# A change to a kernel

A Trainium2 kernel in raw Bass. Each change is traced through the code before it is run; then its result is given, and at the end why.

## The inputs

The reference program's inputs, by name, type and shape:

~~~text
L0_attn_x: float32 [16, 256, 128]
L0_attn_W_q: float32 [128, 1024]
L0_attn_W_k: float32 [128, 1024]
L0_attn_W_v: float32 [128, 1024]
L0_attn_W_o: float32 [1024, 128]
L0_ffn_router_w: float32 [128, 8]
L0_ffn_router_b: float32 [8]
L0_ffn_W1: float32 [8, 128, 64]
L0_ffn_b1: float32 [8, 64]
L0_ffn_W2: float32 [8, 64, 128]
L0_ffn_b2: float32 [8, 128]
L1_attn_W_qkv: float32 [128, 384]
L1_attn_b_qkv: float32 [384]
L1_attn_W_out: float32 [128, 128]
L1_attn_b_out: float32 [128]
L1_attn_rel_emb_k: float32 [129, 8]
L1_attn_rel_emb_v: float32 [129, 8]
L1_ffn_router_w: float32 [128, 8]
L1_ffn_w0_kernel: float32 [8, 128, 688]
L1_ffn_w1_kernel: float32 [8, 128, 688]
L1_ffn_wo_kernel: float32 [8, 688, 128]
~~~

## The kernel

This version passes the check below. Parts that the changes do not touch are left out, as marked.

~~~python
import concourse.bass as bass
from concourse import mybir
from contextlib import ExitStack
F32 = mybir.dt.float32
BF16 = mybir.dt.bfloat16
U32 = mybir.dt.uint32
I32 = mybir.dt.int32
ALU = mybir.AluOpType
ACT = mybir.ActivationFunctionType
AX = mybir.AxisListType
P = 128
B, T, D = 16, 256, 128
NT = B * T // P
TPG = 4
NG = NT // TPG
# ... lines 16 to 19 left out
E = 8
# ... lines 21 to 23 left out
class Pool:
# ... lines 25 to 31 left out
    def sb(self, name, shape, dt=F32):
        return self.ctx.enter_context(self.nc.sbuf_tensor(name, shape, dt))
    def ps(self, name, shape=(P, 512), dt=F32):
        return self.ctx.enter_context(self.nc.psum_tensor(name, list(shape), dt))
    def sem(self, name):
        return self.ctx.enter_context(self.nc.semaphore(name))
class Steps:
    def __init__(self, sem, base=0):
        self.sem, self.base, self.n = sem, base, 0
    def value(self):
        self.n += 1
        return self.base + self.n
def up(n):
    return max(n, 0) if isinstance(n, int) else n
# ... lines 46 to 49 left out
def constants(nc, ident, mask, iota_e, ltri, ones_bf, group_base, one, load, loaded):
    with Pool(nc) as m:
# ... lines 52 to 54 left out
        with nc.Block() as block:
# ... lines 56 to 60 left out
            def _(pool):
# ... lines 62 to 66 left out
                nc.gpsimd.iota(io[:, :], pattern=[[1, E]], base=0, channel_multiplier=0).then_inc(cs, 1)
                nc.gpsimd.iota(io_g[:, :], pattern=[[CAP, NG], [0, TPG]], base=0, channel_multiplier=0).then_inc(cs, 1)
                pool.wait_ge(cs, 7)
                nc.gpsimd.tensor_copy(group_base[:, :], io_g[:, :]).then_inc(cs, 1)
                nc.gpsimd.affine_select(out=ident[:, :], in_=ident[:, :], compare_op=ALU.not_equal, fill=1.0,
                                        base=0, pattern=[[-1, P]], channel_multiplier=1).then_inc(cs, 1)
                nc.gpsimd.affine_select(out=mask[:, 0:T], in_=mask[:, 0:T], compare_op=ALU.is_ge, fill=0.0,
                                        base=0, pattern=[[1, T]], channel_multiplier=-1).then_inc(cs, 1)
                nc.gpsimd.affine_select(out=mask[:, T:T + P], in_=mask[:, T:T + P], compare_op=ALU.is_ge, fill=0.0,
                                        base=0, pattern=[[1, P]], channel_multiplier=-1).then_inc(cs, 1)
                nc.gpsimd.affine_select(out=ltri[:, :], in_=ltri[:, :], compare_op=ALU.is_gt, fill=0.0,
                                        base=0, pattern=[[1, P]], channel_multiplier=-1).then_inc(cs, 1)
                nc.gpsimd.tensor_copy(iota_e[:, :], io[:, :]).then_inc(cs, 1)
                pool.wait_ge(cs, 13)
def norm_stage(nc, x_all, xn_all, xnT_all, ident, router, logits, tag, loaded=None, loads=0):
    with Pool(nc) as m:
# ... lines 83 to 88 left out
        ps_t = [m.ps(f"{tag}ps_t{i}") for i in range(2)]
        ps_l = [m.ps(f"{tag}ps_l{i}", (P, TPG, E)) for i in range(2)]
# ... lines 91 to 100 left out
        with nc.Block() as block:
            @block.vector
            def _(v):
# ... lines 104 to 115 left out
                done(nc.vector.tensor_tensor(rstd[:, :], mean[:, :], mean[:, :], ALU.mult))
                done(nc.vector.tensor_scalar(rstd[:, :], rstd[:, :], 0.25, EPS, ALU.mult, ALU.add))
                done(nc.vector.tensor_tensor(mean[:, :], stats[:, :, 2], stats[:, :, 5], ALU.add))
                done(nc.vector.tensor_scalar(mean[:, :], mean[:, :], 1.0 / D, None, ALU.mult))
                nc.vector.tensor_tensor(rstd[:, :], rstd[:, :], mean[:, :], ALU.add).then_inc(var_ready, 1)
                done(nc.vector.tensor_tensor(mean2[:, :], stats[:, :, 1], stats[:, :, 4], ALU.add))
                done(nc.vector.tensor_scalar(mean2[:, :], mean2[:, :], 0.5, None, ALU.mult))
                v.wait_ge(std_ready, 1)
                done(nc.vector.reciprocal(rstd[:, :], rstd[:, :]))
                def group(half):
                    g = half * 2
                    for i in range(2):
# ... lines 128 to 130 left out
                        for j in range(TPG):
                            t = (g + i) * TPG + j
                            ins = nc.vector.tensor_scalar(xn[i][:, j, :], x_all[:, bass.ds(t, 1), :],
                                                          mean2[:, bass.ds(t, 1)], rstd[:, bass.ds(t, 1)],
                                                          ALU.subtract, ALU.mult)
# ... lines 136 to 142 left out
            def _(a):
                a.wait_ge(var_ready, 1)
                nc.scalar.activation(rstd[:, :], rstd[:, :], ACT.Sqrt).then_inc(std_ready, 1)
                def group(half):
                    g = half * 2
# ... lines 148 to 154 left out
            def _(pe):
                if loaded is not None:
                    pe.wait_ge(loaded, 16 * loads)
                def group(half):
                    g = half * 2
# ... lines 160 to 173 left out
            def _(pool):
                def group(half):
                    g = half * 2
# ... lines 177 to 187 left out
def bc(ap, axis, n):
    shape = list(ap.shape)
    shape.insert(axis, n)
    return ap.unsqueeze(axis).to_broadcast(shape)
def top2_steps(nc, v, done, soft, iota_e, m, tag, exp_start, exp_done):
    shape = [P, NT, E]
    mx = m.sb(tag + "mx", [P, NT])
    done(nc.vector.reduce_max(mx[:, :], soft[:, :, :], AX.X))
    nc.vector.tensor_tensor(soft[:, :, :], soft[:, :, :], bc(mx[:, :], 2, E), ALU.subtract).then_inc(exp_start, 1)
    v.wait_ge(exp_done, 1)
    done(nc.vector.reduce_sum(mx[:, :], soft[:, :, :], AX.X))
    done(nc.vector.reciprocal(mx[:, :], mx[:, :]))
    done(nc.vector.tensor_tensor(soft[:, :, :], soft[:, :, :], bc(mx[:, :], 2, E), ALU.mult))
    picks = []
    rest = soft
    for k in range(2):
# ... lines 204 to 207 left out
        done(nc.vector.reduce_max(gate[:, :], rest[:, :, :], AX.X))
        done(nc.vector.tensor_tensor(hot[:, :, :], rest[:, :, :], bc(gate[:, :], 2, E), ALU.is_equal))
        done(nc.vector.tensor_scalar(cand[:, :, :], hot[:, :, :], -16.0, None, ALU.mult))
        done(nc.vector.tensor_tensor(cand[:, :, :], cand[:, :, :], bc(iota_e[:, :], 1, NT), ALU.add))
        done(nc.vector.tensor_reduce(idx[:, :], cand[:, :, :], AX.X, ALU.min))
        done(nc.vector.tensor_tensor(hot[:, :, :], cand[:, :, :], bc(idx[:, :], 2, E), ALU.is_equal))
        done(nc.vector.tensor_scalar(idx[:, :], idx[:, :], 16.0, None, ALU.add))
        picks.append((hot, idx, gate))
        if k == 0:
            rest = m.sb(tag + "rest", shape)
            done(nc.vector.tensor_tensor(cand[:, :, :], soft[:, :, :], hot[:, :, :], ALU.mult))
            done(nc.vector.tensor_tensor(rest[:, :, :], soft[:, :, :], cand[:, :, :], ALU.subtract))
    return picks
def ffn0_stage(nc, x_all, xnT_all, logits, router_b, W1, b1, W2, b2, ident, iota_e, attn_load, attn_loaded):
    with Pool(nc) as m:
# ... lines 223 to 233 left out
        ps_h = [m.ps(f"f0ps_h{i}") for i in range(FC0)]
        ps_w = [m.ps(f"f0ps_w{i}") for i in range(2)]
        ps_t = m.ps("f0ps_t")
        ps_y = m.ps("f0ps_y", (P, TPG, D))
# ... lines 238 to 251 left out
        with nc.Block() as block:
# ... lines 253 to 263 left out
            def _(v):
# ... lines 265 to 269 left out
                done(nc.vector.tensor_tensor(wt[:, :, :], logits[:, :, :], bc(rb[:, :], 1, NT), ALU.add))
# ... lines 271 to 273 left out
                done(nc.vector.tensor_tensor(g1[:, :], g1[:, :], den[:, :], ALU.mult))
                done(nc.vector.tensor_tensor(g2[:, :], g2[:, :], den[:, :], ALU.mult))
                done(nc.vector.tensor_tensor(hot1[:, :, :], hot1[:, :, :], bc(g1[:, :], 2, E), ALU.mult))
                done(nc.vector.tensor_tensor(hot2[:, :, :], hot2[:, :, :], bc(g2[:, :], 2, E), ALU.mult))
                nc.vector.tensor_tensor(wt[:, :, :], hot1[:, :, :], hot2[:, :, :], ALU.add).then_inc(wt_ready, 1)
                def group(g):
                    for c in range(FC0):
                        v.wait_ge(h_ready, g * FC0 + c + 1)
                        v.wait_ge(w_done, g * FC0 + c + 1)
                        nc.vector.tensor_tensor(hw[:, c, :], h[:, c, :], ps_w[c % 2][:, :], ALU.mult).then_inc(hw_ready, 1)
# ... lines 284 to 289 left out
            def _(a):
# ... lines 291 to 294 left out
                def group(g):
                    a.wait_ge(w_done, g * FC0)
                    nc.scalar.activation(wx[:, :, :, :], bc(wt[:, bass.ds(g * TPG, TPG), :], 3, FF0 // E), ACT.Copy).then_inc(wx_ready, 1)
# ... lines 298 to 305 left out
            def _(pe):
# ... lines 307 to 312 left out
                def group(g, last=False):
# ... lines 314 to 317 left out
                    for c in range(FC0):
                        if c >= 2:
                            pe.wait_ge(hw_ready, up(g * FC0 + c - 1))
# ... lines 321 to 338 left out
def attn0_stage(nc, x_all, xnT_all, w_in, w_out, loaded, mask, one, zeros, clear):
    HB = T + P
    with Pool(nc) as m:
# ... lines 342 to 349 left out
        ps_qk = m.ps("a0ps_qk", (P, 2, T))
        ps_v = m.ps("a0ps_v", (P, 2, P))
        ps_A = [m.ps(f"a0ps_A{i}") for i in range(2)]
        ps_M = [m.ps(f"a0ps_M{i}") for i in range(2)]
        ps_o = m.ps("a0ps_o")
        ps_y = m.ps("a0ps_y", (P, 2, D))
# ... lines 356 to 365 left out
        with nc.Block() as block:
# ... lines 367 to 372 left out
            def _(pool):
                def copy(dst, src):
                    return nc.gpsimd.tensor_tensor(dst, src, one[:, :].to_broadcast([P, P]) if len(dst.shape) == 2
                                                   else bc(one[:, :].to_broadcast([P, P]), 1, 2), ALU.mult)
# ... lines 377 to 388 left out
            def _(pe):
# ... lines 390 to 395 left out
                def scores(b, p):
                    pe.wait_ge(qk_ready, b * PAIRS + p + 1)
                    for h in range(2):
                        r = slice(h * DK, (h + 1) * DK)
# ... lines 400 to 415 left out
                def outputs(b, p):
                    pe.wait_ge(o_ready, b * PAIRS + p + 1)
                    pe.wait_ge(v_ready, b * PAIRS + p + 1)
                    rows = [slice(h * DK, (h + 1) * DK) for h in range(2)]
                    for h, r in enumerate(rows):
                        pe.wait_ge(M_ready, (b * PAIRS + p) * 2 + h + 1)
                        nc.tensor.matmul(ps_o[r, 0:T], vv[:, 0, r], MT[h][:, 0:T], start=True, stop=False)
                    for h, r in enumerate(rows):
# ... lines 424 to 479 left out
            def _(v):
                nc.vector.memset(zeros[:, :, :], 0.0).then_inc(zero_ready, 1)
                def batch(b):
                    with v.Fori(0, PAIRS) as p:
                        for h in range(2):
                            v.wait_ge(A_done, (b * PAIRS + p) * 2 + h + 1)
                            nc.vector.tensor_tensor(AT[h][:, :], ps_A[h][:, 0:HB], mask[:, :], ALU.mult).then_inc(A_ready, 1)
                        for h in range(2):
                            v.wait_ge(M_done, (b * PAIRS + p) * 2 + h + 1)
                            nc.vector.tensor_tensor(MT[h][:, :], ps_M[h][:, 0:HB], mask[:, :], ALU.mult).then_inc(M_ready, 1)
# ... lines 490 to 514 left out
def gate1_stage(nc, logits, iota_e, ltri, ones_bf, gates, slot_ids, send_ids, group_base):
    with Pool(nc) as m:
# ... lines 517 to 525 left out
        ps_p = [m.ps(f"g1ps_p{k}", (P, TPG, NG, E)) for k in range(2)]
# ... lines 527 to 531 left out
        with nc.Block() as block:
            @block.vector
            def _(v):
# ... lines 535 to 542 left out
                for k in range(2):
                    hot, idx, gate = picks[k]
                    v.wait_ge(place_done, k + 1)
                    done(nc.vector.tensor_copy(place[:, :, :].rearrange("p (g q) e -> p q g e", q=TPG), ps_p[k][:, :, :, :]))
                    done(nc.vector.tensor_scalar(kept[:, :, :], place[:, :, :], float(CAP), None, ALU.is_lt))
                    done(nc.vector.tensor_tensor(kept[:, :, :], kept[:, :, :], hot[:, :, :], ALU.mult))
                    if k == 0:
                        nc.vector.tensor_copy(keptb[:, :, :], kept[:, :, :]).then_inc(kept_ready, 1)
                    done(nc.vector.tensor_tensor(place[:, :, :], place[:, :, :], kept[:, :, :], ALU.mult))
                    done(nc.vector.reduce_sum(pos[:, :], place[:, :, :], AX.X))
                    done(nc.vector.reduce_sum(flat[:, :], kept[:, :, :], AX.X))
                    done(nc.vector.tensor_scalar(slot[:, :], idx[:, :], float(ET), None, ALU.mult))
                    done(nc.vector.tensor_tensor(slot[:, :], slot[:, :], pos[:, :], ALU.add))
                    done(nc.vector.tensor_tensor(slot[:, :], slot[:, :], group_base[:, :], ALU.add))
                    done(nc.vector.tensor_tensor(gates[:, k, :], gate[:, :], flat[:, :], ALU.mult))
                    done(nc.vector.tensor_tensor(pos[:, :], slot[:, :], flat[:, :], ALU.mult))
                    done(nc.vector.tensor_copy(slot_ids[:, k, :], pos[:, :]))
                    done(nc.vector.tensor_scalar(gone[:, :], flat[:, :], -DROPPED, DROPPED, ALU.mult, ALU.add))
# ... lines 561 to 568 left out
            def _(pe):
                def tiles(t, q):
                    return t[:, :, :].rearrange("p (g q) e -> p q g e", q=TPG)[:, q, :, :]
                for k in range(2):
# ... lines 573 to 575 left out
                    for q in range(TPG):
# ... lines 577 to 579 left out
                        for n, (w, src, r) in enumerate(terms):
                            ins = nc.tensor.matmul(ps_p[k][:, q, :, :], w[:, :], tiles(src, r),
                                                   start=(n == 0), stop=(n == len(terms) - 1))
                    ins.then_inc(place_done, 1)
def ffn1_stage(nc, w0_d, w1_d, wo_d, slots_dram, eo_dram, xn_all, send_ids, ident, x_all, b_out):
# ... lines 585 to 587 left out
    with Pool(nc) as m:
# ... lines 589 to 596 left out
        ps_t = [m.ps(f"f1ps_t{i}") for i in range(2)]
        ps_a = [m.ps(f"f1ps_a{i}") for i in range(2)]
        ps_b = [m.ps(f"f1ps_b{i}") for i in range(2)]
        ps_o = [m.ps(f"f1ps_o{i}", (P, GH, D)) for i in range(2)]
# ... lines 601 to 612 left out
        with nc.Block() as block:
            @block.sync
            def _(sp):
                def experts(half, r):
                    for i in range(2):
                        e = r * 2 + i
                        g = slice(half * GH, (half + 1) * GH)
                        sp.wait_ge(o_done, up(half * E + e - 1))
# ... lines 621 to 629 left out
            def _(pool):
                def experts(half, r):
                    for i in range(2):
                        e = r * 2 + i
                        pool.wait_ge(o_ready, half * E + e + 1)
                        pool.dma_start(eo_v[bass.ds(e, 1), :, half * GH:(half + 1) * GH, :], eo[i][:, :, :]).then_inc(stored[i], 16)
                scatter(nc, slots_dram, xn_all, send_ids, range(NT // 2, NT), sent)
                nc.gpsimd.tensor_tensor(x_all[:, :, :], x_all[:, :, :], bc(b_out[:, :], 1, NT), ALU.add).then_inc(biased, 1)
                pool.wait_ge(sent, 16 * NT)
                for half in range(2):
                    rolled(pool, E // 2, lambda r: experts(half, r))
# ... lines 641 to 644 left out
            def _(pe):
                def transposes(R, i):
                    pe.wait_ge(loaded[i], (R + 1) * (16 * NL))
                    pe.wait_ge(xT_ready, up(R * 2 + i - 1))
# ... lines 649 to 651 left out
                def step(R, i, last=False):
                    q = R * 2 + i
                    pe.wait_ge(xT_ready, q + 1)
                    for u in range(HC):
                        n = hrows(u)
                        pe.wait_ge(a_ready, up(q * HC + u - 1))
                        pe.wait_ge(hid_ready, up(q * HC + u - 1))
# ... lines 659 to 663 left out
                    pe.wait_ge(o_ready, up(q - 1))
# ... lines 665 to 678 left out
            def _(a):
# ... lines 680 to 682 left out
                def step(R, i, last=False):
                    q = R * 2 + i
                    for u in range(HC):
                        n = hrows(u)
                        a.wait_ge(a_done, q * HC + u + 1)
                        a.wait_ge(hid_ready, up(q * HC + u - 1))
# ... lines 689 to 702 left out
            def _(v):
                def pair(R):
                    for i in range(2):
                        q = R * 2 + i
                        for u in range(HC):
                            n = hrows(u)
                            v.wait_ge(a_ready, q * HC + u + 1)
                            v.wait_ge(b_done, q * HC + u + 1)
                            nc.vector.tensor_tensor(hid[0:n, u, :], ge[0:n, u % 2, :], ps_b[u % 2][0:n, :], ALU.mult).then_inc(hid_ready, 1)
                rolled(v, PAIRS1, pair)
def scatter(nc, slots_dram, xn_all, send_ids, tiles, sent):
    for t in tiles:
        for k in range(2):
            nc.gpsimd.indirect_dma_start(
                out=slots_dram, out_offset=bass.IndirectOffsetOnAxis(ap=send_ids[:, k, t:t + 1], axis=0),
                in_=xn_all[:, t, :], in_offset=None, bounds_check=SLOTS - 1, oob_is_err=False).then_inc(sent, 16)
H1 = 16
HP = H1 // 2
QUARTERS = 4
PQ = HP // QUARTERS
HD = D // H1
REL = 64
NREL = 2 * REL + 1
# ... lines 726 to 731 stand in the diff
QW = QUAD * HD
TAB = 2 * T - 1
STACK = 16 * PARTS * (1 + PARTS)
class Attn1Front:
    def __init__(self, m):
        self.w_in = m.sb("a1w_in", [P, 3, D])
        self.w_out = m.sb("a1w_out", [P, D])
        self.qkf = m.sb("a1qkf", [P, 2, T])
        self.low = m.sb("a1low", [P, 2, T])
        self.prt = m.sb("a1prt", [P, PARTS, 2, T], BF16)
        self.stk = [m.sb(f"a1stk{i}", [KS, 2, H1, T], BF16) for i in range(2)]
        names = ("loaded xb_ready qk_done qk_ready split parts_out stacked0 stacked1 v_done v_ready R_done R_ready "
                 "S_done S_ready P_ready T_done Ta_ready Tv_ready X_done X_ready c_done cT_ready rrep_ready "
                 "rdT_done rdT_ready y_done y_added pool_step vec_step cleared ids_ready rows_in first_added combined").split()
        names += [f"skew_out{q}" for q in range(QUARTERS)]
        names += [f"skew_in{q}" for q in range(QUARTERS)]
        self.sm = {n: m.sem("a1" + n) for n in names}
        self.stacked = [self.sm["stacked0"], self.sm["stacked1"]]
def multiply_qk(nc, front, ps_p, xnT_all, n):
    for w in range(2):
        ins = nc.tensor.matmul(ps_p[:, w, :], front.w_in[:, w, :], xnT_all[:, bass.ds(n * T, T)], start=True, stop=True)
    ins.then_inc(front.sm["qk_done"], 1)
def keep_qk(nc, act, front, ps_p, bias_q, bias_k, n):
# ... lines 755 to 757 left out
    nc.scalar.activation(qkf[:, 0, :], ps_p[:, 0, :], ACT.Identity, bias=bias_q[:, 0:1], scale=float(HD) ** -0.5)
    nc.scalar.activation(qkf[:, 1, :], ps_p[:, 1, :], ACT.Identity, bias=bias_k[:, 0:1]).then_inc(front.sm["qk_ready"], 1)
def split_qk(ops, eng, front, one, n, free, count):
    sm, prt, low = front.sm, front.prt, front.low
# ... lines 762 to 764 left out
    for k in range(PARTS):
        ins = ops.tensor_tensor(prt[:, k, :, :], src[:, :, :], bc(one[:, :].to_broadcast([P, T]), 1, 2), ALU.mult)
# ... lines 767 to 777 left out
def stack(sp, front, parts, n, par, cs=range(PARTS)):
    sp.wait_ge(front.sm["parts_out"], (n + 1) * 16)
    stk = front.stk
    k_rows = parts.rearrange("(h d) k w t -> (d k) w h t", d=HD)
    q_rows = parts.rearrange("(h d) k w t -> d k w h t", d=HD)
    for c in cs:
        rows = slice(c * PARTS * HD, (c + 1) * PARTS * HD)
        sp.dma_start(stk[par][rows, 1, :, :], k_rows[:, 1, :, :]).then_inc(front.stacked[par], 16)
        for k in range(PARTS):
            sp.dma_start(stk[par][c * PARTS * HD + k:(c + 1) * PARTS * HD:PARTS, 0, :, :],
                         q_rows[:, (k + c) % PARTS, 0, :, :]).then_inc(front.stacked[par], 16)
class TableInputs:
    LOADS = 1 + 3 + 2 + 2 + 1
    def __init__(self, m):
        self.rk = m.sb("t1rk", [HD, NREL])
        self.rv = m.sb("t1rv", [1, TAB, HD])
        self.edge_v = m.sb("t1edge_v", [P, 2, HD])
# ... lines 795 to 798 left out
def load_table_inputs(sp, tin, rel_k, rel_v, b_qkv, b_out):
# ... lines 800 to 804 left out
    load(rv[:, 0:lo, :], rel_v[0:1, :].unsqueeze(1).to_broadcast([1, lo, HD]))
    load(rv[:, lo:lo + NREL, :], rel_v.unsqueeze(0))
    load(rv[:, lo + NREL:TAB, :], rel_v[NREL - 1:NREL, :].unsqueeze(1).to_broadcast([1, TAB - lo - NREL, HD]))
    for n, row in enumerate((NREL - 1, 0)):
# ... lines 809 to 812 left out
def tables1_stage(nc, a, tin, front, xnT_all, xn_all, send_ids, ident, one, bias_q, bias_k, bias_v, rel_st, tabs, pick, fold):
    with Pool(nc) as m:
        rk, rv, edge_v, bq, bv = tin.rk, tin.rv, tin.edge_v, tin.bq, tin.bv
        rpad = m.sb("t1rpad", [HD, 2, BAND])
        rlow = m.sb("t1rlow", [HD, 2, BAND])
        parts = [m.sb(f"t1parts{i}", [HD, 2, BAND], BF16) for i in range(PARTS)]
        rvd = m.sb("t1rvd", [1, 2, TAB, HD])
        own = m.sem("t1step")
        own_p = m.sem("t1pool_step")
# ... lines 822 to 825 left out
        ps_p = m.ps("t1ps_p", (P, 2, T))
        sent = m.sem("t1sent")
        rv_dram = a["rv_table"]
        with nc.Block() as block:
            @block.sync
            def _(sp):
                to = front.sm["loaded"]
                sp.dma_start(front.w_in[:, :, :], a["L1_attn_W_qkv"].rearrange("d (w n) -> d w n", w=3)).then_inc(to, 16)
                sp.dma_start(front.w_out[:, :], a["L1_attn_W_out"]).then_inc(to, 16)
                sp.dma_start(xnT_all[:, B * T:(B + 2) * T], xnT_all[:, 0:2 * T]).then_inc(to, 16)
                sp.wait_ge(made, 1)
                for c in range(PARTS):
                    for k in range(PARTS):
                        sp.dma_start(rel_st[c * PARTS * HD + k:(c + 1) * PARTS * HD:PARTS, :, :], parts[k][:, :, :]).then_inc(moved, 16)
# ... lines 840 to 845 left out
            def _(pe):
                pe.wait_ge(front.sm["loaded"], 16 * 3)
                for n in range(2):
                    pe.wait_ge(front.sm["qk_ready"], n)
                    multiply_qk(nc, front, ps_p, xnT_all, n)
            @block.scalar
            def _(act):
                act.wait_ge(biased, 2)
                keep_qk(nc, act, front, ps_p, bias_q, bias_k, 0)
                keep_qk(nc, act, front, ps_p, bias_q, bias_k, 1)
                act.wait_ge(listed, 16)
                for n, (it, jt, ig) in enumerate(TABLES):
                    first = jt * P - (it * P + ig * GI + GI - 1) + T - 1
                    flat = rv_dram[it].rearrange("t d -> (t d)")
                    src = bass.AP(flat.tensor, flat.offset + first * HD, [[HD, P], [1, P]])
                    act.dma_start(tabs[:, n, :], src).then_inc(moved, 16)
            @block.vector
            def _(v):
# ... lines 864 to 868 left out
                nc.vector.tensor_scalar(bias_q[:, :], bq[:, 0:1], float(HD) ** -0.5, None, ALU.mult).then_inc(biased, 1)
# ... lines 870 to 873 left out
                done(nc.vector.tensor_copy(rpad[:, 0, 0:REL - 1], rpad[:, 0, REL - 1:REL].to_broadcast([HD, REL - 1])))
                done(nc.vector.tensor_copy(rpad[:, 1, NREL:BAND], rpad[:, 1, NREL - 1:NREL].to_broadcast([HD, REL - 1])))
# ... lines 876 to 878 left out
                done(nc.vector.tensor_tensor(rlow[:, :, :], rlow[:, :, :], parts[1][:, :, :], ALU.subtract))
                nc.vector.tensor_copy(parts[2][:, :, :], rlow[:, :, :]).then_inc(made, 1)
                split_qk(nc.vector, v, front, one, 0, made, 0)
                for n in range(2):
                    row = TAB - 1 if n == 0 else 0
                    ins = nc.vector.tensor_tensor(rvd[:, n, :, :], rv[:, :, :], rv[:, row:row + 1, :].to_broadcast([1, TAB, HD]), ALU.subtract)
                    done(ins)
                    done(nc.vector.tensor_tensor(bias_v[:, n, :, :], bv[:, :].rearrange("p (h d) -> p h d", h=H1),
                                                 bc(edge_v[:, n, :], 1, H1), ALU.add))
                done(nc.vector.memset(fold[:, :, :], 0.0))
                for q in range(QUAD):
                    ins = nc.vector.tensor_reduce(fold[:, q, q * HD:(q + 1) * HD],
                                                  ident[:, :].rearrange("p (r d) -> p d r", d=HD), AX.X, ALU.add)
                ins.then_inc(made, 1)
                v.wait_ge(made, 2)
                split_qk(nc.vector, v, front, one, 1, front.sm["parts_out"], 16)
# ... lines 895 to 907 stand in the diff
          for jt in range(2) if jt == it or (ig >= REL // GI if it == 0 else ig < REL // GI)]
def attn1_stage(nc, front, x_all, xnT_all, a, gates, slot_ids, ident, one, bias_q, bias_k, bias_v, rel_st, tabs, pick, fold):
    skew, parts = a["skew"], a["parts"]
    S2 = 2 * B
    LAG = 2
    RING = 4
    with Pool(nc) as m:
        w_in, w_out, prt, stk = front.w_in, front.w_out, front.prt, front.stk
        xb = m.sb("a1xb", [P, T])
        vx = m.sb("a1vx", [P, 2, 2, H1, QW])
        Rt = m.sb("a1Rt", [P, HP, BAND, 2])
        Sb = m.sb("a1Sb", [P, HP, 2 * REL + BAND, 2])
# ... lines 920 to 926 stand in the diff
        taker = m.sb("a1taker", [1, HP])
        den = [m.sb(f"a1den{i}", [P, H1]) for i in range(2)]
        rden = m.sb("a1rden", [P, H1])
        rrep = m.sb("a1rrep", [P, H1, HD])
        rdT = m.sb("a1rdT", [P, P])
        cT = m.sb("a1cT", [P, P])
# ... lines 933 to 941 stand in the diff
        stacked = [sm["stacked0"], sm["stacked1"]]
        skew_out = [sm[f"skew_out{q}"] for q in range(QUARTERS)]
        skew_in = [sm[f"skew_in{q}"] for q in range(QUARTERS)]
        last = S2 - 1
        def steps(eng, step):
            for i in range(4):
                step(0, i)
            with eng.Fori(1, B // 2) as r:
                for i in range(4):
                    step(r, i)
        def tile_of(i):
            i %= 4
            return i % 2, i // 2
        def place(h):
            return h % (2 * RING)
        def bias_of(it, hp, n):
            c0 = REL * (1 - it)
            return Sb[:, hp, c0:c0 + T, n]
        def tiles_behind(r, i):
            return 2 if not isinstance(r, int) else i
        with nc.Block() as block:
            @block.tensor
# ... lines 964 to 976 stand in the diff
                    ins.then_inc(sm["v_done"], 1)
                def rel_scores(s, it, par, hp):
                    pe.wait_ge(sm["R_ready"], s * HP + hp)
                    for n in range(2):
                        ins = nc.tensor.matmul(ps_R[:, n, :], stk[par][:, 0, 2 * hp + n, it * P:(it + 1) * P], rel_st[:, it, :],
                                               start=True, stop=True)
                    ins.then_inc(sm["R_done"], 1)
                def key_scores(s, it, par, hp):
                    pe.wait_ge(sm["S_ready"], up(s * H1 + 2 * (hp - 1)))
                    for n in range(2):
                        h = 2 * hp + n
                        ins = nc.tensor.matmul(ps_S[hp % 2][:, n, :], stk[par][:, 0, h, it * P:(it + 1) * P],
                                               stk[par][:, 1, h, :], start=True, stop=True)
                    ins.then_inc(sm["S_done"], 1)
                def transposes(s, k):
                    pe.wait_ge(sm["P_ready"], s * H1 + 2 * k + 2)
                    pe.wait_ge(sm["Ta_ready" if k % 2 == 0 else "Tv_ready"], s * 4 + k // 2)
                    for n in range(2):
                        for jt in range(2):
# ... lines 996 to 1014 stand in the diff
                        pe.wait_ge(sm["rdT_ready"], s + 1)
                        pe.wait_ge(sm["v_ready"], b + 1)
                    for part in range(2):
                        for g in range(H1 // QUAD):
                            h = g * QUAD + q
# ... lines 1020 to 1030 stand in the diff
                    pe.wait_ge(sm["y_added"], s)
                    nc.tensor.transpose(rdT_ps, rrep[:, :, :].rearrange("p h d -> p (h d)"), ident[:, :]).then_inc(sm["rdT_done"], 1)
                def project_out(s):
                    pe.wait_ge(sm["cT_ready"], s + 1)
                    nc.tensor.matmul(y_ps, cT[:, :], w_out[:, :], start=True, stop=True).then_inc(sm["y_done"], 1)
                def step(r, i):
                    s = r * 4 + i
                    it, par = tile_of(i)
                    nit, npar = tile_of(i + 1)
                    pit = 1 - it
                    behind = tiles_behind(r, i)
                    prev_b = r * 2 + par - (1 if it == 0 else 0)
                    for hp in range(HP):
                        key_scores(s, it, par, hp)
                        if it == 1 and hp == 0:
                            pe.wait_ge(stacked[npar], (r + 1 + (1 if i == 3 else 0)) * STACK)
                        rel_scores(s + 1, nit, npar, hp)
                        if hp >= LAG:
                            transposes(s, hp - LAG)
                        elif behind >= 1:
                            transposes(s - 1, hp + HP - LAG)
                        if it == 1 and hp == 1:
                            project_qk(r * 2 + par + 2)
                        if behind >= 2 and hp == 1:
                            project_out(s - 2)
# ... lines 1056 to 1063 stand in the diff
                                folds(s - 1)
                        if it == 0 and hp == 7:
                            project_v(r * 2 + par)
                pe.wait_ge(sm["loaded"], 16 * 3)
                pe.wait_ge(stacked[0], STACK)
                for hp in range(HP):
                    rel_scores(0, 0, 0, hp)
                steps(pe, step)
                for k in range(HP - LAG, HP):
# ... lines 1073 to 1079 stand in the diff
                folds(last)
                project_out(last)
            @block.scalar
            def _(act):
                def keep_R(s, hp):
                    act.wait_ge(sm["R_done"], s * HP + hp + 1)
                    if hp % PQ == 0:
                        act.wait_ge(skew_in[hp // PQ], s * 16)
                    nc.scalar.activation(Rt[:, hp, :, :], ps_R[:, :, :].rearrange("p n c -> p c n"), ACT.Copy).then_inc(sm["R_ready"], 1)
                def exponentials(s, it, hp):
                    for h in (2 * hp, 2 * hp + 1):
                        act.wait_ge(sm["S_ready"], s * H1 + h + 1)
                        nc.scalar.activation(Pm[:, place(h), :], Pm[:, place(h), :], ACT.Exp, bias=nmx[it][:, h:h + 1], scale=-1.0,
                                             accum_out=den[it][:, h:h + 1]).then_inc(sm["P_ready"], 1)
                def keep_rdT(s):
                    act.wait_ge(sm["rdT_done"], s + 1)
                    act.wait_ge(sm["cT_ready"], s)
                    nc.scalar.activation(rdT[:, :], rdT_ps, ACT.Copy).then_inc(sm["rdT_ready"], 1)
                def keep_T(s, it, k):
                    act.wait_ge(sm["T_done"], s * HP + k + 1)
                    act.wait_ge(sm["c_done"], up(s - 1))
                    nc.scalar.activation(PT[it][:, :, 2 * k:2 * k + 2, :].rearrange("p j h i -> p h j i"), ps_T[k % 2][:, :, :, :],
                                         ACT.Copy).then_inc(sm["Ta_ready"], 1)
                def step(r, i):
                    s = r * 4 + i
                    it, par = tile_of(i)
                    behind = tiles_behind(r, i)
                    for hp in range(HP):
                        keep_R(s + 1, hp)
                        exponentials(s, it, hp)
                        if hp % 2 == 0:
                            if hp >= LAG:
                                keep_T(s, it, hp - LAG)
                            elif behind >= 1:
                                keep_T(s - 1, 1 - it, hp + HP - LAG)
                        if behind >= 1 and hp == 2:
                            keep_rdT(s - 1)
                        if it == 1 and hp == 1:
                            keep_qk(nc, act, front, ps_p, bias_q, bias_k, r * 2 + par + 2)
# ... lines 1119 to 1124 left out
            def _(v):
                def keep_v(n):
                    v.wait_ge(sm["v_done"], n + 1)
                    v.wait_ge(sm["c_done"], n * 2)
                    for tile in range(2):
                        to = vx[:, tile, :, :, :].rearrange("p j (g q) c -> p j g q c", q=QUAD)
                        src = ps_p[:, 0, :].rearrange("p (j g q d) -> p j g q d", j=2, q=QUAD, d=HD)
                        bias = bias_v[:, tile, :, :].rearrange("p (g q) d -> p g q d", q=QUAD)
                        for q in range(QUAD):
                            ins = nc.vector.tensor_tensor(to[:, :, :, q, q * HD:(q + 1) * HD], src[:, :, :, q, :],
                                                          bc(bias[:, :, q, :], 1, 2), ALU.add)
                    ins.then_inc(sm["v_ready"], 1)
                def add_scores(r, i, hp):
                    s = r * 4 + i
                    it, par = tile_of(i)
                    if hp % PQ == 0:
                        v.wait_ge(skew_in[hp // PQ], (s + 1) * 16)
                    v.wait_ge(sm["S_done"], s * HP + hp + 1)
                    v.wait_ge(sm["T_done"], up(s * HP + hp + 1 - RING))
                    nc.vector.memset(taker[:, hp:hp + 1], 0.0)
                    for n in range(2):
                        h = 2 * hp + n
                        nc.vector.tensor_tensor_reduce(out=Pm[:, place(h), :], in0=ps_S[hp % 2][:, n, :], in1=bias_of(it, hp, n),
# ... lines 1148 to 1157 stand in the diff
                    v.wait_ge(sm["y_done"], s)
                    nc.vector.tensor_tensor(cT[:, :], ctx_ps, rdT[:, :], ALU.mult).then_inc(sm["cT_ready"], 1)
                def add_y(s):
                    v.wait_ge(sm["y_done"], s + 1)
                    xs = x_all[:, bass.ds(s, 1), :]
                    nc.vector.tensor_tensor(xs, xs, y_ps.unsqueeze(1), ALU.add).then_inc(sm["y_added"], 1)
                def combine(s):
                    v.wait_ge(sm["rows_in"], (s + 1) * 32)
                    v.wait_ge(sm["y_added"], s + 1)
                    xs = x_all[:, bass.ds(s, 1), :]
                    for k in range(2):
                        if k == 1:
                            v.wait_ge(sm["first_added"], s + 1)
                        nc.vector.scalar_tensor_tensor(out=xs, in0=rows[:, k:k + 1, :], scalar=gates[:, k, bass.ds(s, 1)], in1=xs,
                                                       op0=ALU.mult, op1=ALU.add).then_inc(sm["first_added" if k == 0 else "combined"], 1)
                def invert(s, it):
                    v.wait_ge(sm["P_ready"], (s + 1) * H1)
# ... lines 1175 to 1177 left out
                    nc.vector.tensor_copy(rrep[:, :, :], bc(rden[:, :], 2, HD)).then_inc(sm["rrep_ready"], 1)
                def keep_T(s, it, k):
                    v.wait_ge(sm["T_done"], s * HP + k + 1)
                    v.wait_ge(sm["c_done"], up(s - 1))
                    nc.vector.tensor_copy(PT[it][:, :, 2 * k:2 * k + 2, :].rearrange("p j h i -> p h j i"),
                                          ps_T[k % 2][:, :, :, :]).then_inc(sm["Tv_ready"], 1)
                def step(r, i):
                    s = r * 4 + i
                    it, par = tile_of(i)
                    behind = tiles_behind(r, i)
                    for hp in range(HP):
                        add_scores(r, i, hp)
                        if hp == 0:
                            if behind >= 2:
                                divide(s - 2)
                            if it == 1:
                                keep_v(r * 2 + par)
                        if hp == 1 and behind >= 1:
                            invert(s - 1, 1 - it)
                        if hp % 2 == 1:
                            if hp >= LAG:
                                keep_T(s, it, hp - LAG)
                            elif behind >= 1:
# ... lines 1201 to 1208 stand in the diff
                nc.vector.memset(Sb[:, :, 0:REL, :], 0.0)
                nc.vector.memset(Sb[:, :, REL + BAND:2 * REL + BAND, :], 0.0).then_inc(sm["cleared"], 1)
                v.wait_ge(sm["cleared"], 1)
                steps(v, step)
                divide(last - 1)
# ... lines 1214 to 1220 stand in the diff
                add_y(last)
                combine(last)
                v.wait_ge(sm["combined"], 2 * B)
            @block.gpsimd
            def _(pool):
                def copy_x(n):
                    pool.wait_ge(sm["v_done"], n)
                    nc.gpsimd.tensor_copy(xb[:, :], xnT_all[:, bass.ds(n * T, T)]).then_inc(sm["xb_ready"], 1)
                def gather(s):
                    pool.wait_ge(sm["combined"], s)
                    nc.gpsimd.tensor_copy(ids[:, :, :], slot_ids[:, :, bass.ds(s, 1)]).then_inc(sm["ids_ready"], 1)
                    pool.wait_ge(sm["ids_ready"], s + 1)
                    nc.gpsimd.tensor_tensor(pool_taker[:, :], one[:, :], one[:, :], ALU.mult)
                    for k in range(2):
                        nc.gpsimd.indirect_dma_start(
                            out=rows[:, k, :], out_offset=None, in_=a["eo"],
                            in_offset=bass.IndirectOffsetOnAxis(ap=ids[:, k, :], axis=0)).then_inc(sm["rows_in"], 16)
# ... lines 1238 to 1252 left out
            def _(sp):
                def send_band(s, it, q):
                    ps = slice(q * PQ, (q + 1) * PQ)
                    sp.wait_ge(sm["R_ready"], s * HP + (q + 1) * PQ)
                    c0 = 0 if it == 0 else 2 * (P - 1)
                    sp.dma_start(skew[it][:, ps, c0:c0 + 2 * BAND], Rt[:, ps, :, :].rearrange("p n c h -> p n (c h)")).then_inc(skew_out[q], 16)
                def fetch_band(s, it, q):
                    ps = slice(q * PQ, (q + 1) * PQ)
                    sp.wait_ge(skew_out[q], (s + 1) * 16)
                    flat = skew[it].rearrange("i n c -> (i n c)")
                    sp.dma_start(Sb[:, ps, REL:REL + BAND, :].rearrange("p n c h -> p n (c h)"),
                                 bass.AP(flat.tensor, flat.offset + 2 * (q * PQ * PITCH + P - 1),
                                         [[2 * (HP * PITCH - 1), P], [2 * PITCH, PQ], [1, 2 * BAND]])).then_inc(skew_in[q], 16)
                def step(r, i):
# ... lines 1267 to 1269 left out
                    def fill(c):
                        if it == 0:
                            stack(sp, front, parts, r * 2 + par + 1, 1 - par, (c,))
                    fill(0)
                    send_band(s + 1, nit, 0)
                    fetch_band(s, it, 3)
                    fill(1)
                    send_band(s + 1, nit, 1)
                    fetch_band(s + 1, nit, 0)
                    fill(2)
# ... lines 1280 to 1304 left out
                sp.dma_start(out.rearrange("b (t p) d -> p (b t) d", p=P), x_all[:, :, :]).then_inc(stored, 16)
                sp.wait_ge(stored, 16)
def program(nc, a):
    with Pool(nc) as m:
        ident = m.sb("ident", [P, P])
        iota_e = m.sb("iota_e", [P, E])
        ltri = m.sb("ltri", [P, P], BF16)
        ones_bf = m.sb("ones_bf", [P, P], BF16)
        group_base = m.sb("group_base", [P, NT])
        one = m.sb("one", [P, 1])
        router = m.sb("router", [P, 2, E])
        x_all = m.sb("x_all", [P, NT, D])
        xnT_all = m.sb("xnT_all", [P, (B + 2) * T])
        gates = m.sb("gates", [P, 2, NT])
        slot_ids = m.sb("slot_ids", [P, 2, NT], U32)
        bias_q = m.sb("bias_q", [P, 1])
        bias_k = m.sb("bias_k", [P, 1])
# ... lines 1322 to 1328 stand in the diff
            zeros = t.sb("zeros", [P, SLOTS // P, ZW])
            tin = TableInputs(t)
            def prepare(sp, zeroed):
                clear_dram(sp, zeros, a["slots"], a["skew"], zeroed)
                load_table_inputs(sp, tin, a["L1_attn_rel_emb_k"], a["L1_attn_rel_emb_v"], a["L1_attn_b_qkv"], a["L1_attn_b_out"])
            with Pool(nc) as g:
                mask = g.sb("mask", [P, T + P])
                logits = g.sb("logits0", [P, NT, E])
                x_dram = a["L0_attn_x"].rearrange("b (t p) d -> p (b t) d", p=P)
                load = [(x_all[:, :, :], x_dram), (router[:, 0, :], a["L0_ffn_router_w"]), (router[:, 1, :], a["L1_ffn_router_w"])]
                x_loaded = g.sem("x_loaded")
                w_in0 = g.sb("a0w_in", [P, 3, H0 * DK])
                w_out0 = g.sb("a0w_out", [P, PAIRS, D])
                w_loaded = g.sem("a0loaded")
                constants(nc, ident, mask, iota_e, ltri, ones_bf, group_base, one, load, x_loaded)
                norm_stage(nc, x_all, None, xnT_all, ident, router[:, 0, :], logits, "n0", x_loaded, len(load))
# ... lines 1345 to 1351 left out
            with Pool(nc) as g:
# ... lines 1353 to 1357 left out
                tables1_stage(nc, a, tin, front, xnT_all, xn_all, send_ids, ident, one,
                              bias_q, bias_k, bias_v, rel_st, tabs, pick, fold)
                ffn1_stage(nc, a["L1_ffn_w0_kernel"], a["L1_ffn_w1_kernel"], a["L1_ffn_wo_kernel"], a["slots"], a["eo"],
                           xn_all, send_ids, ident, x_all, tin.b_out)
        attn1_stage(nc, front, x_all, xnT_all, a, gates, slot_ids, ident, one, bias_q, bias_k, bias_v, rel_st, tabs, pick, fold)
# ... lines 1363 to 1367 left out
def kernel(**inputs):
# ... lines 1369 to 1381 left out
    aps["rv_table"] = nc.dram_tensor("rv_table", (2, TAB, HD), F32, kind="Internal").ap()
# ... lines 1383 to 1386 left out
~~~

## The check

Each version is built for the chip and then run in the instruction-level simulator with its race detector on. The run must end, and the outputs must be finite and agree with the reference within bounds. A version can fail by a data race, a semaphore race, a deadlock, NaN or inf, wrong values, a read of memory that it has not written, or a refusal by the build. The simulator fills memory that was never written with NaN and refuses most reads of bytes that still belong to an earlier tile.

## Change 1, to the kernel above

~~~diff
--- before.py
+++ after.py
@@ -726,6 +726,7 @@
 BAND = P + REL
 PITCH = BAND + P - 1
 GI = 16
+GH1 = GI // 2
 PARTS = 3
 KS = PARTS * PARTS * HD
 QUAD = 4
@@ -895,13 +896,15 @@
             @block.gpsimd
             def _(pool):
                 nc.gpsimd.memset(pick[:, :], 1.0).then_inc(own_p, 1)
-                pool.wait_ge(own_p, 1)
-                nc.gpsimd.affine_select(out=pick[:, :], in_=pick[:, :], compare_op=ALU.is_ge, fill=0.0,
-                                        base=-(GI - 1) * HD, pattern=[[HD, GI]], channel_multiplier=1).then_inc(own_p, 1)
-                pool.wait_ge(own_p, 2)
-                nc.gpsimd.affine_select(out=pick[:, :], in_=pick[:, :], compare_op=ALU.is_ge, fill=0.0,
-                                        base=GI * HD - 1, pattern=[[-HD, GI]], channel_multiplier=-1).then_inc(own_p, 1)
-                pool.wait_ge(own_p, 3)
+                for half in range(2):
+                    rows = slice(half * GH1 * HD, (half + 1) * GH1 * HD)
+                    pool.wait_ge(own_p, 1 + 2 * half)
+                    nc.gpsimd.affine_select(out=pick[rows, :], in_=pick[rows, :], compare_op=ALU.is_ge, fill=0.0,
+                                            base=-(GH1 - 1) * HD, pattern=[[HD, GH1]], channel_multiplier=1).then_inc(own_p, 1)
+                    pool.wait_ge(own_p, 2 + 2 * half)
+                    nc.gpsimd.affine_select(out=pick[rows, :], in_=pick[rows, :], compare_op=ALU.is_ge, fill=0.0,
+                                            base=GH1 * HD - 1, pattern=[[-HD, GH1]], channel_multiplier=-1).then_inc(own_p, 1)
+                pool.wait_ge(own_p, 5)
                 scatter(nc, a["slots"], xn_all, send_ids, range(NT // 2), sent)
                 pool.wait_ge(sent, 16 * NT)
 TABLES = [(it, jt, ig) for it in range(2) for ig in range(P // GI)
@@ -920,7 +923,7 @@
         Pm = m.sb("a1Pm", [P, 2 * RING, T])
         nmx = [m.sb(f"a1nmx{i}", [P, H1]) for i in range(2)]
         PT = [m.sb(f"a1PT{i}", [P, 2, H1, P]) for i in range(2)]
-        X = m.sb("a1X", [P, H1, P])
+        X = m.sb("a1X", [P, H1, P // GI, GH1])
         ids = m.sb("a1ids", [P, 2, 1], U32)
         rows = m.sb("a1rows", [P, 2, D])
         pool_taker = m.sb("a1pool_taker", [P, 1])
@@ -933,9 +936,9 @@
         ps_S = [m.ps(f"a1ps_S{i}", (P, 2, T)) for i in range(2)]
         ps_R = m.ps("a1ps_R", (P, 2, BAND))
         ps_T = [m.ps(f"a1ps_T{i}", (P, 2, 2, P)) for i in range(2)]
-        ps_X0 = m.ps("a1ps_X", (P, 2, H1, GI))
+        ps_X0 = m.ps("a1ps_X", (P, 4, H1, GH1))
         ps_p = m.ps("a1ps_p", (P, 2, T))
-        ps_X = [ps_X0[:, :, :, :], ps_p[:, :, :].rearrange("p n (h i) -> p n h i", h=H1)]
+        ps_X = [ps_X0[:, :, :, :], ps_p[:, :, :].rearrange("p n (m h i) -> p (n m) h i", m=2, h=H1)]
         ps_c = m.ps("a1ps_c", (P, 512))
         ctx_ps, rdT_ps, y_ps = ps_c[:, 0:P], ps_c[:, P:2 * P], ps_c[:, 2 * P:3 * P]
         sm = front.sm
@@ -964,13 +967,13 @@
             def _(pe):
                 def project_qk(n):
                     pe.wait_ge(sm["v_ready"], up(n - 1))
-                    pe.wait_ge(sm["X_ready"], up((n - 2) * 8))
+                    pe.wait_ge(sm["X_ready"], up((n - 2) * 4))
                     pe.wait_ge(sm["qk_ready"], n)
                     multiply_qk(nc, front, ps_p, xnT_all, n)
                 def project_v(n):
                     pe.wait_ge(sm["xb_ready"], n + 1)
                     pe.wait_ge(sm["qk_ready"], n + 2)
-                    pe.wait_ge(sm["X_ready"], n * 8)
+                    pe.wait_ge(sm["X_ready"], n * 4)
                     for j in range(2):
                         ins = nc.tensor.matmul(ps_p[:, 0, j * D:(j + 1) * D], xb[:, j * P:(j + 1) * P], w_in[:, 2, :],
                                                start=True, stop=True)
@@ -996,19 +999,22 @@
                             ins = nc.tensor.transpose(ps_T[k % 2][:, n, jt, :], Pm[:, place(2 * k + n), jt * P:(jt + 1) * P], ident[:, :])
                     ins.then_inc(sm["T_done"], 1)
                 def rel_values(s, b, it, k):
-                    pe.wait_ge(sm["X_ready"], up(s * 4 + k - 1))
+                    pe.wait_ge(sm["X_ready"], up(s * 2 + k - 1))
                     if k == 1:
                         pe.wait_ge(sm["v_ready"], b + 1)
                         pe.wait_ge(sm["qk_ready"], b + 3)
                     if k == 0:
                         pe.wait_ge(sm["Ta_ready"], (s + 1) * 4)
                         pe.wait_ge(sm["Tv_ready"], (s + 1) * 4)
-                    for n in range(2):
-                        ig = 2 * k + n
+                    for n in range(4):
+                        ig = 4 * k + n
                         use = [(t, jt) for t, (i2, jt, g2) in enumerate(TABLES) if (i2, g2) == (it, ig)]
                         for q, (t, jt) in enumerate(use):
-                            ins = nc.tensor.matmul(ps_X[k % 2][:, n, :, :], tabs[:, t, :], PT[it][:, jt, :, ig * GI:(ig + 1) * GI],
-                                                   start=(q == 0), stop=(q == len(use) - 1))
+                            for half in range(2):
+                                cols = slice(half * GH1 * HD, (half + 1) * GH1 * HD)
+                                i0 = ig * GI + (1 - half) * GH1
+                                ins = nc.tensor.matmul(ps_X[k][cols, n, :, :], tabs[:, t, cols], PT[it][:, jt, :, i0:i0 + GH1],
+                                                       start=(q == 0), stop=(q == len(use) - 1))
                     ins.then_inc(sm["X_done"], 1)
                 def weigh(s, b, it, q):
                     if q == 0:
@@ -1020,11 +1026,14 @@
                             nc.tensor.matmul(ctx_ps[g * QW:(g + 1) * QW, :], vx[:, it, part, h, :], PT[it][:, part, h, :],
                                              start=(q == 0 and part == 0), stop=False)
                 def folds(s):
-                    pe.wait_ge(sm["X_ready"], (s + 1) * 4)
+                    pe.wait_ge(sm["X_ready"], (s + 1) * 2)
                     for q in range(QUAD):
                         for g in range(H1 // QUAD):
-                            ins = nc.tensor.matmul(ctx_ps[g * QW:(g + 1) * QW, :], fold[:, q, :], X[:, g * QUAD + q, :],
-                                                   start=False, stop=(q == QUAD - 1))
+                            to = ctx_ps[g * QW:(g + 1) * QW, :].rearrange("p (n s i) -> p n s i", s=2, i=GH1)
+                            for half in range(2):
+                                rows = slice(half * GH1 * HD, (half + 1) * GH1 * HD)
+                                ins = nc.tensor.matmul(to[:, :, 1 - half, :], fold[rows, q, :], X[rows, g * QUAD + q, :, :],
+                                                       start=False, stop=(q == QUAD - 1))
                     ins.then_inc(sm["c_done"], 1)
                 def reciprocals(s):
                     pe.wait_ge(sm["rrep_ready"], s + 1)
@@ -1056,8 +1065,8 @@
                         if behind >= 1:
                             if hp == 2:
                                 reciprocals(s - 1)
-                            if 2 <= hp < 6:
-                                rel_values(s - 1, prev_b, pit, hp - 2)
+                            if 2 <= hp < 6 and hp % 2 == 0:
+                                rel_values(s - 1, prev_b, pit, hp // 2 - 1)
                             if 3 <= hp < 7:
                                 weigh(s - 1, prev_b, pit, hp - 3)
                             if hp == 7:
@@ -1073,7 +1082,7 @@
                     transposes(last, k)
                 project_out(last - 1)
                 reciprocals(last)
-                for k in range(4):
+                for k in range(2):
                     rel_values(last, B - 1, 1, k)
                 for q in range(QUAD):
                     weigh(last, B - 1, 1, q)
@@ -1148,10 +1157,10 @@
                                                        scale=-1.0, scalar=3.0e38, op0=ALU.add, op1=ALU.min,
                                                        accum_out=nmx[it][:, h:h + 1]).then_inc(sm["S_ready"], 1)
                 def pick_diagonal(s, k):
-                    v.wait_ge(sm["X_done"], s * 4 + k + 1)
+                    v.wait_ge(sm["X_done"], s * 2 + k + 1)
                     v.wait_ge(sm["c_done"], s)
-                    out = X[:, :, k * 2 * GI:(k + 1) * 2 * GI].rearrange("p h (n i) -> p n h i", n=2)
-                    nc.vector.tensor_tensor(out, ps_X[k % 2], bc(bc(pick[:, :], 1, H1), 1, 2), ALU.mult).then_inc(sm["X_ready"], 1)
+                    out = X[:, :, k * 4:(k + 1) * 4, :].rearrange("p h n i -> p n h i")
+                    nc.vector.tensor_tensor(out, ps_X[k], bc(bc(pick[:, :], 1, H1), 1, 4), ALU.mult).then_inc(sm["X_ready"], 1)
                 def divide(s):
                     v.wait_ge(sm["c_done"], s + 1)
                     v.wait_ge(sm["rdT_ready"], s + 1)
@@ -1201,8 +1210,8 @@
                                 keep_T(s - 1, 1 - it, hp + HP - LAG)
                         if hp == 1 and behind >= 2:
                             add_y(s - 2)
-                        if behind >= 1 and 3 <= hp < 7:
-                            pick_diagonal(s - 1, hp - 3)
+                        if behind >= 1 and 3 <= hp < 7 and hp % 2 == 1:
+                            pick_diagonal(s - 1, (hp - 3) // 2)
                         if hp == 7 and behind >= 2:
                             combine(s - 2)
                 nc.vector.memset(vx[:, :, :, :, :], 0.0)
@@ -1214,7 +1223,7 @@
                 invert(last, 1)
                 keep_T(last, 1, HP - 1)
                 add_y(last - 1)
-                for k in range(4):
+                for k in range(2):
                     pick_diagonal(last, k)
                 combine(last - 1)
                 divide(last)
@@ -1322,7 +1331,7 @@
         bias_v = m.sb("bias_v", [P, 2, H1, HD])
         rel_st = m.sb("rel_st", [KS, 2, BAND], BF16)
         tabs = m.sb("tabs", [P, len(TABLES), P])
-        pick = m.sb("pick", [P, GI])
+        pick = m.sb("pick", [P, GH1])
         fold = m.sb("fold", [P, QUAD, QW])
         front = Attn1Front(m)
         with Pool(nc) as t:
~~~

### Trace

1. Hunks in order.
- Constants: adds `GH1 = 8`. Already fixed: `HD = 8`, `GI = 16`, `QW = 32`.
- `tables1_stage` pool: `pick` is built in two 64-partition halves; `own_p` waits become 1, 2, 3, 4, 5.
- `X` goes from `[P,16,128]` to `[P,16,8,8]`.
- `ps_X0` becomes `(P,4,16,8)`; `ps_X[1]` views `ps_p` as `p (n m) h i`.
- `project_qk`, `project_v`: `X_ready` factor 8 becomes 4.
- `rel_values`: `X_ready` wait `s*2+k-1`; four `ig` per call; each matmul is split into two halves writing `ps_X[k][cols]`.
- `folds`: wait `(s+1)*2`; each matmul is split by `rows` 0:64 and 64:128, both into `ctx_ps`.
- PE `step`: `rel_values` at hp 2 and 4; the tail loop runs 2 trips.
- `pick_diagonal`: wait `s*2+k+1`, four `n` per call.
- Vector `step`: picks at hp 3 and 5; the tail runs 2 trips.
- `pick` becomes `[P,8]`.

2. `own_p`. The memset gives 1. Half 0 waits for 1 (→2), then 2 (→3). Half 1 waits for 3 (→4), then 4 (→5). The last wait is 5. Each select waits on the completion of the one before it, so the chain is exact.

3. Values of `pick`. With channel c counted from the slice start, the two selects keep `c + 8i − 56 ≥ 0` and `63 − c − 8i ≥ 0`, which gives `i = 7 − c//8`. If the channel were instead the absolute partition, rows 64..127 would have `63 − c − 8i < 0` everywhere and would be all zero. The Trainium skill does not say how `affine_select` counts channels on a slice starting at partition 64, so this stays open as a wrong-value risk.

4. Table arithmetic. Column `a*8+d` of `tabs[:, t, :]` belongs to query `15 − a` of the group (the old `pick`, and `first` built with `+ GI − 1`). Half 0 covers a = 0..7, queries 15..8, and `i0 = ig*16 + 8`; local i = 7 − a gives query 15 − a. Half 1 has a = 8 + a', `i0 = ig*16`, local i = 7 − a', which is again 15 − a. In `folds`, `to[:, :, 1 - half, :]` puts half 0 at columns `n*16+8..15` and half 1 at `n*16+0..7`. The indices agree on both sides.

5. Shapes and space. `ps_X0` holds 4·16·8 = 512 fp32, one bank as before. `ps_p` is (2, 256) with 256 = 2·16·8, so the view is `[P,4,16,8]`. `X` shrinks from 8 KiB to 4 KiB per partition. The `rel_values` matmul has lhsT `[128,64]`, rhs `[128,16,8]`, and an output of 64 partitions × 128 columns starting at 0 or 64. In `folds` lhsT and rhs both start at partition 0 or both at 64, and the output starts at `g*32`. These start partitions are among the legal tile positions.

6. Accumulation bits in `rel_values`. The two halves write quadrants 0–1 and 2–3. The Trainium skill, "PSUM — Partial Sum Buffer", states that a first matmul clears the bits of the bank only on the quadrants it writes. For an `ig` with two tables the order is q0h0 (start), q0h1 (start), q1h0, q1h1. The start of q0h1 leaves the bits of h0 set, so q1h0 adds. The next `n` starts only once the group of the previous `n` is closed, and the clear touches no data. Every column of both halves is written before `X_done`.

7. `X_done` and `X_ready` now step 2 per tile.
- `pick_diagonal(0,0)` waits for 1, `(0,1)` for 2, `(31,1)` for 64, the final count.
- `rel_values(s,k)` overwrites `ps_X[k]`, last read by pick (s−1,k), whose increment is number 2(s−1)+k+1 = 2s+k−1. For s=5, k=1 that is 10, which matches the wait.
- `folds(s)` waits for 2s+2, both picks; for s=31 it waits for 64.
- `v.wait_ge(sm["c_done"], s)` still guards `X` against `folds(s−1)`.

8. Sharing of `ps_p`. `project_v(b)` runs at hp 7 of s = 2b and waits for 4b, the picks through tile 2b−1, issued at vector hp 3 and 5 of that step. `project_qk(b+2)` runs at hp 1 of s = 2b+1 and waits for 4b. The last use of `ps_X[1]` was tile 2b−1, since `rel_values(2b,1)` comes later, at hp 4. That call keeps its `v_ready ≥ b+1` and `qk_ready ≥ b+3` waits under `k == 1`. The old third use (k = 3) is gone along with its need for a wait.

9. Deadlock? PE hp 2 needs pick (s−2,0), from the previous vector step. Vector hp 3 needs `X_done` from PE hp 2, and vector hp 5 needs it from PE hp 4. PE hp 4 also waits for `qk_ready` (scalar hp 1) and `v_ready` (vector hp 0), both earlier. PE hp 7 needs the pick at vector hp 5, which needs only `S_done` up to hp 5. All edges point backwards in hp, so no cycle forms. In the tail the vector's two picks follow `add_y(last - 1)`, and `project_out(last - 1)` comes before `rel_values` on PE.

10. Neighbours on TensorE in `folds`. Before the change each matmul contracted over all 128 rows. Now, for q=0, g=0:
- half 0: `fold[0:64]`, `X[0:64]`, row tile 0, output `ctx_ps[0:32]`, columns 8..15, 24..31 and so on;
- half 1, the next instruction: `fold[64:128]`, `X[64:128]`, row tile 64, output `ctx_ps[0:32]`, columns 0..7, 16..23 and so on.

Both land in the single bank of `ps_c`, quadrant 0. The loop body has no wait between them, and the only increment is `ins.then_inc(sm["c_done"], 1)` after the last one. The Trainium skill, "TensorE: Matmul & The Clock Gate", states that matmuls start and end in program order, but that those on different row groups run concurrently, starting about 4 ns apart. Program order therefore does not separate them in time. The PSUM page cited in step 6 states that different row tiles must not access one bank at once, that software has to synchronise them, and that two such writes to one bank × quadrant raise the collision error at four or more fp32 columns. Each matmul here writes 64 columns. Disjoint columns do not help, since the rule is per bank × quadrant. The same pair recurs for all 16 (q, g). This is an unordered PSUM bank conflict, first met at `folds(0)` in step s = 1, hp 7.

11. `rel_values` by the same test. Both halves use the full 128 rows and differ only in output partitions, so they are column tiles on different quadrants, which may share a bank.

12. Weighing. Semaphore counts, shapes, indices and the accumulation bits all close. The channel question of step 3 could only show as wrong values at the end of the run. The row-tile pair of step 10 is present on every schedule, from the first `folds`, with no wait between the two writes to `ps_c`. It ranks first, and the forecast is a PSUM bank conflict.

Verdict before the run: it fails with a data race (chance of passing: 24 in 100).

### Result

The version failed with a data race.

~~~text
PsumBankConflict: PSUM bank conflict (core 0): PE WRITE(a1ps_c) and the earlier PE WRITE(a1ps_c) both use PSUM bank 7, partitions 0-31, and nothing orders them: the earlier instruction is PE instruction #3918 and engine PE is only synchronized with PE instructions through #3897. PSUM collision: two Tensor Engine matmuls from different row tiles (stationary operands at SBUF partitions 0 and 64, tiling mode 64x32) write the same PSUM bank quadrant (partitions 0-31 and 0-31) without ordering. The PE array runs different row tiles of one tiling mode concurrently; on trn2 this is NRT error 1004 (PSUM_COLLISION) at 4 or more fp32 columns per matmul and silently wrong sums at 1-2 columns.
Prior Instruction I-3776 :  PE Matmult wait:S[a1X_ready]>=2 out=[dt.float32@a1ps_c_set+8:[[512, 32], [16, 8], [1, 8]]] in=[dt.float32@a1X_set:[[1024, 64], [1, 64]], dt.float32@fold_set:[[128, 64], [1, 32]]] start_tensor_calc=False stop_tensor_calc=False tile_size=(64, 32) tile_position=(0, 0) 
Current Instruction I-3777 :  PE Matmult out=[dt.float32@a1ps_c_set:[[512, 32], [16, 8], [1, 8]]] in=[dt.float32@a1X_set+65536:[[1024, 64], [1, 64]], dt.float32@fold_set+8192:[[128, 64], [1, 32]]] start_tensor_calc=False stop_tensor_calc=False tile_size=(64, 32) tile_position=(64, 0) 
~~~

## Trying a fix

Step 10 found it: PE I-3776 and I-3777 are the halves for q=0, g=0, at tile positions (0, 0) and (64, 0), both in partitions 0-31 of bank 7, `a1ps_c`. A repair must complete one row tile's matmuls before the other's begin.

~~~diff
--- before.py
+++ after.py
@@ -744,5 +744,5 @@
         names = ("loaded xb_ready qk_done qk_ready split parts_out stacked0 stacked1 v_done v_ready R_done R_ready "
                  "S_done S_ready P_ready T_done Ta_ready Tv_ready X_done X_ready c_done cT_ready rrep_ready "
-                 "rdT_done rdT_ready y_done y_added pool_step vec_step cleared ids_ready rows_in first_added combined").split()
+                 "rdT_done rdT_ready y_done y_added pool_step vec_step cleared ids_ready rows_in first_added combined folded").split()
         names += [f"skew_out{q}" for q in range(QUARTERS)]
         names += [f"skew_in{q}" for q in range(QUARTERS)]
@@ -1028,12 +1028,14 @@
                 def folds(s):
                     pe.wait_ge(sm["X_ready"], (s + 1) * 2)
-                    for q in range(QUAD):
-                        for g in range(H1 // QUAD):
-                            to = ctx_ps[g * QW:(g + 1) * QW, :].rearrange("p (n s i) -> p n s i", s=2, i=GH1)
-                            for half in range(2):
-                                rows = slice(half * GH1 * HD, (half + 1) * GH1 * HD)
+                    for half in range(2):
+                        rows = slice(half * GH1 * HD, (half + 1) * GH1 * HD)
+                        for q in range(QUAD):
+                            for g in range(H1 // QUAD):
+                                to = ctx_ps[g * QW:(g + 1) * QW, :].rearrange("p (n s i) -> p n s i", s=2, i=GH1)
                                 ins = nc.tensor.matmul(to[:, :, 1 - half, :], fold[rows, q, :], X[rows, g * QUAD + q, :, :],
                                                        start=False, stop=(q == QUAD - 1))
-                    ins.then_inc(sm["c_done"], 1)
+                        ins.then_inc(sm["folded" if half == 0 else "c_done"], 1)
+                        if half == 0:
+                            pe.wait_ge(sm["folded"], s + 1)
                 def reciprocals(s):
                     pe.wait_ge(sm["rrep_ready"], s + 1)
~~~

All 16 matmuls of row tile 0 complete before `folded` reaches s + 1, and only then does row tile 64 start. The next tile's half 0 waits through `X_ready` and `c_done` for the previous half 1. `folded` rises once per tile, after the preceding wait, so its count is exact. The remaining risks are one more semaphore and the values of `pick` on rows 64 to 127, which the first fault left unchecked. A pass is likely. Chance of passing: 77 in 100.

The patched version stopped with an error in the simulator.

~~~text
RuntimeError: I-3793: start=False matmul into a1ps_c outside an open accumulation group in that PSUM bank (none started, already stopped, or the data belongs to another group): missing start=True?
~~~

### A second try, on top of the first

The `PsumBankConflict` no longer shows; the new message names another fault, which the first one hid and the first patch kept. With `folds` starting at I-3776, its 16 matmuls of half 0 run through I-3791. The wait on `folded` is then I-3792, so I-3793 is likely the first matmul of half 1, q=0, g=0. `weigh` opened one group per 32 partitions of `ctx_ps`, over all 128 columns. `stop=(q == QUAD - 1)` closes it at half 0, q=3, before half 1 adds with `start=False`. Change 1 set this off by splitting each matmul under an unchanged stop flag: its own order also put a half 1 after the stopping half 0. The stop has to come only with the last half's last q, once for each g.

~~~diff
--- before.py
+++ after.py
@@ -1034,5 +1034,5 @@
                                 to = ctx_ps[g * QW:(g + 1) * QW, :].rearrange("p (n s i) -> p n s i", s=2, i=GH1)
                                 ins = nc.tensor.matmul(to[:, :, 1 - half, :], fold[rows, q, :], X[rows, g * QUAD + q, :, :],
-                                                       start=False, stop=(q == QUAD - 1))
+                                                       start=False, stop=(half == 1 and q == QUAD - 1))
                         ins.then_inc(sm["folded" if half == 0 else "c_done"], 1)
                         if half == 0:
~~~

Each group in `ctx_ps` now stays open from `weigh` through both halves and is stopped once, by half 1 at q=3, before `c_done`. The wait on `folded` remains. One risk is that the stop covers only the columns of half 1, although the message speaks of a group in the bank. The others are the same flag in `rel_values`, whose halves lie in different quadrants, and the values of `pick`. A pass is more likely than not. Chance of passing: 75 in 100.

The patched version passed the check.

The passing run confirms both repairs together: the wait on `folded` orders the row tiles, and the later stop keeps the group open. No run tested the stop hunk without the wait, and the patched version was not run on a chip. The patch cures the conflict, giving up only the overlap of the two row tiles in `folds`. Try 1's "must complete one row tile's matmuls" is too strong: separate bank quadrants, or one row tile, would also do.

## Why change 1 failed

The rule that decides the case stands in the Trainium skill, "PSUM — Partial Sum Buffer": different row tiles writing one bank × quadrant at the same time collide, even on disjoint columns. A chip would therefore be harmed too. In the original kernel these matmuls contracted all 128 rows, so no second row tile existed.

The second fault has a different rule. The simulator takes these `start=False` matmuls only inside an open accumulation group, and a stop on some of the columns closes the group for the rest of that bank's quadrant. Before the change one matmul per q and g wrote all 128 columns, so `stop=(q == QUAD - 1)` came with the last write. On a chip, the same page says, the flag for the last matmul has no observable effect; the early stop is a fault to the check.

The page also cites the vendor guide, which forbids row tiles the same bank outright at one time. The wait on `folded` separates all of half 0 from all of half 1, so it meets that stricter wording too.

The trace in hindsight. Step 10 decided it, and the first message confirms its pair, quadrant and `folds(0)`.

Step 12, "the accumulation bits all close", passed over the stop flag. Step 6 looked at `rel_values` alone, and no step followed `stop=(q == QUAD - 1)` through the split matmuls of `folds`, where the run after the first patch stopped.

Step 8, "The old third use (k = 3)", is false: `ps_X[k % 2]` used `ps_X[1]` at k = 1 and k = 3, so it was the second use.

Step 9, "needs only `S_done` up to hp 5", is false: `pick_diagonal` waits on `X_done` and `c_done`, and `add_scores` on `T_done` and `skew_in`. Its no-cycle claim also passed over the left-out scalar and sync lines.

Step 11, "differ only in output partitions", is too strong: the halves also differ in `cols` and `i0`. Its conclusion on column tiles stands.

Step 3's doubt is settled for the simulator: the patched version keeps the change's `affine_select` calls and its outputs agree with the reference. Rows 64 to 127 of `pick` all zero would have dropped half of the relative values.

To carry over. When a change splits a matmul's contraction into operands starting at different partitions, list the PSUM bank and quadrant that each row tile writes. Two row tiles of one tiling mode in one bank × quadrant with no wait or explicit drain between them collide, even on disjoint columns and in program order. Then check that the stop flag comes only with the last matmul of the group.
